# A change to a kernel

A Trainium2 kernel in raw Bass for eight cores. Each change is traced through the code before it is run; then its result is given, and at the end why.

## The inputs

From the reference program:

~~~python
kernel_name = 'mk_macaron_d1_jaxref_4096_d1529a'
def setup_inputs(seed: int = 0):
    np.random.seed(seed)
    _w = jnp.asarray
    def _L0_attn_setup():
        import jax, jax.numpy as jnp
        import numpy as np
        BH = 32
        BW = 32
        key = jax.random.key(seed)
        k1, k2, k3, k4 = jax.random.split(key, 4)
        B, S, K, N = (2, 2048, 4096, 4096)
        data = jax.random.normal(k1, (B, S, K), dtype=jnp.float32)
        weight = jax.random.normal(k2, (N, K), dtype=jnp.float32) * 0.02
        bias = jax.random.normal(k3, (N,), dtype=jnp.float32) * 0.02
        Nb, Kb = (N // BH, K // BW)
        block_on = jax.random.uniform(k4, (Nb, Kb)) < 0.3
        mask = jnp.repeat(jnp.repeat(block_on, BH, axis=0), BW, axis=1).astype(jnp.int32)
        return {'data': data, 'mask': mask, 'weight': weight, 'bias': bias}
    _L0_attn_in = _L0_attn_setup()
    def _L0_ffn_setup():
        import jax, jax.numpy as jnp
        import numpy as np
        O, G, GS = (4096, 32, 128)
        I = G * GS
        B, S = (2, 2048)
        key = jax.random.key(seed)
        k1, k2, k3, k4, k5 = jax.random.split(key, 5)
        x = jax.random.normal(k1, (B, S, I), dtype=jnp.float32)
        qweight = jax.random.randint(k2, (O, G, GS), 0, 16, dtype=jnp.int32)
        scales = jax.random.uniform(k3, (O, G, 1), dtype=jnp.float32) * 0.05 + 0.001
        scaled_zeros = jax.random.normal(k4, (O, G, 1), dtype=jnp.float32) * 0.05
        bias = jax.random.normal(k5, (O,), dtype=jnp.float32) * 0.02
        return {'x': x, 'qweight': qweight, 'scales': scales, 'scaled_zeros': scaled_zeros, 'bias': bias}
    _L0_ffn_in = _L0_ffn_setup()
    _d = {
        "L0_attn_data": _L0_attn_in["data"],
        "L0_attn_mask": _L0_attn_in["mask"],
        "L0_attn_weight": _L0_attn_in["weight"],
        "L0_attn_bias": _L0_attn_in["bias"],
        "L0_ffn_qweight": _L0_ffn_in["qweight"],
        "L0_ffn_scales": _L0_ffn_in["scales"],
        "L0_ffn_scaled_zeros": _L0_ffn_in["scaled_zeros"],
        "L0_ffn_bias": _L0_ffn_in["bias"],
    }
    _x0 = _d["L0_attn_data"]
    _d["L0_attn_data"] = jax.random.normal(jax.random.fold_in(jax.random.key(seed), 1), (4, 2048, 4096), dtype=_x0.dtype)
    del _x0
    return _d
~~~

## The kernel

This version passes the check below.

~~~python
import ml_dtypes
import numpy as np
from contextlib import ExitStack
import concourse.bass as bass
import concourse.mybir as mybir
from concourse.bass_utils import run_bass_kernel_spmd
F32 = mybir.dt.float32
BF16 = mybir.dt.bfloat16
I16 = mybir.dt.int16
I32 = mybir.dt.int32
I8 = mybir.dt.int8
AF = mybir.ActivationFunctionType
ALU = mybir.AluOpType
AX = mybir.AxisListType
D = 4096
TOK = 1024
EPS = 1e-5
NB = 8
NS = 8
NG = 4
NGRP = 3 * NS * NG
NMASK = 64
WTILES = 256
def w_slot(i):
    return i % 3 if i < 16 else (i - 16) % 6
def w_uses(i):
    return len([k for k in range(i + 1) if w_slot(k) == w_slot(i)])
def w_before(i):
    return max([k for k in range(i) if w_slot(k) == w_slot(i)], default=-1)
def by_act(l, k):
    return k < (2 if l else 1)
def copied_by_act(l, t, k):
    return k >= 2 if l else t < 7
def pieces(l, t, k, which):
    return len([1 for n in range(32 * l + 4 * t + k + 1) if which(n // 32, n // 4 % 8, n % 4)])
def tr_bank(l, t, k):
    if l == 0:
        return 4 + k if t < 4 else t + k % (8 - t)
    return k + t if t < 2 else 4 + k
def tr_before(l, t, k):
    b = tr_bank(l, t, k)
    before = [(u, m) for u in range(t + 1) for m in range(4) if (u, m) < (t, k) and tr_bank(l, u, m) == b]
    return before[-1] if before else None
def tr_last(l, b):
    last = [(u, m) for u in range(8) for m in range(4) if tr_bank(l, u, m) == b]
    return last[-1] if last else None
def build_nc():
    nc = bass.Bass("TRN2", target_bir_lowering=False, dynamic_dma_scratch_size=256)
    x_in = nc.dram_tensor("x_in", [TOK, D], F32, kind="ExternalInput").ap()
    qd = nc.dram_tensor("qd", [NS * NG * 4, 128, 1024], I16, kind="ExternalInput").ap()
    wd = nc.dram_tensor("wd", [WTILES, 128, 512], F32, kind="ExternalInput").ap()
    md = nc.dram_tensor("md", [128, 128 * 256], I32, kind="ExternalInput").ap()
    sd = nc.dram_tensor("sd", [32, D], F32, kind="ExternalInput")
    zd = nc.dram_tensor("zd", [32, D], F32, kind="ExternalInput")
    fb = nc.dram_tensor("fb", [1, D], F32, kind="ExternalInput")
    ab = nc.dram_tensor("ab", [1, D], F32, kind="ExternalInput")
    idn = nc.dram_tensor("idn", [128, 128], BF16, kind="ExternalInput").ap()
    y = nc.dram_tensor("y", [TOK, D], F32, kind="ExternalOutput").ap()
    st = ExitStack()
    E = st.enter_context
    R = E(nc.sbuf_tensor("R", [128, NB * D], F32))
    xnT = E(nc.sbuf_tensor("xnT", [128, NB * D], BF16))
    ring = [E(nc.sbuf_tensor(f"ring{i}", [128, 4096], BF16)) for i in range(2)]
    bias_sb = E(nc.sbuf_tensor("bias_sb", [128, 256], F32))
    stats = E(nc.sbuf_tensor("stats", [128, NB * 48], F32))
    idn_sb = E(nc.sbuf_tensor("idn_sb", [128, 128], BF16))
    bm = E(nc.sbuf_tensor("bm", [128, 128], BF16))
    mv = E(nc.sbuf_tensor("mv", [128, 2 * NB], F32))
    istd = E(nc.sbuf_tensor("istd", [128, NB], F32))
    nmi = E(nc.sbuf_tensor("nmi", [128, NB], F32))
    stU = ExitStack()
    S4 = stU.enter_context(nc.sbuf_tensor("S4", [128, 512], F32))
    zf = stU.enter_context(nc.sbuf_tensor("zf", [128, 512], F32))
    Z4 = stU.enter_context(nc.sbuf_tensor("Z4", [128, 512], BF16))
    bmsum = stU.enter_context(nc.sbuf_tensor("bmsum", [128, 128], F32))
    stU.close()
    wst = [E(nc.sbuf_tensor(f"wst{i}", [128, 512], F32)) for i in range(3)]
    stX = ExitStack()
    xnp = [stX.enter_context(nc.sbuf_tensor(f"xnp{i}", [128, 1024], BF16)) for i in range(3)]
    stX.close()
    stM = ExitStack()
    mk = [stM.enter_context(nc.sbuf_tensor(f"mk{i}", [128, 512], I32)) for i in range(3)]
    stM.close()
    wst += [E(nc.sbuf_tensor(f"wst{i}", [128, 512], F32)) for i in range(3, 6)]
    ps = [E(nc.psum_tensor(f"ps{t}", [128, 512], F32)) for t in range(NB)]
    def sem(name):
        return E(nc.semaphore(name))
    s_x = [[sem(f"x_in{t}_{h}") for h in range(2)] for t in range(NB)]
    s_q = [[sem(f"q_in{r}_{c}") for c in range(4)] for r in range(2)]
    s_S = sem("S_in")
    s_zf = sem("zf_in")
    s_b = sem("bias_in")
    s_m = [sem(f"mask_in{i}") for i in range(3)]
    s_wt = [sem(f"wt_in{i}") for i in range(6)]
    s_id = sem("idn_in")
    s_y = sem("y_out")
    p_acc = sem("pe_slab_of_block")
    p_free = sem("pe_chunk_read")
    p_tr = sem("pe_piece_transposed")
    v_prod = sem("v_q_times_scale")
    v_w = sem("v_chunk_dequantized")
    v_wm = sem("v_tile_masked")
    v_ev = sem("v_accumulated")
    v_te = sem("v_piece_copied")
    v_bn = sem("v_bnstats")
    v_agg = sem("v_aggregated")
    v_eps = sem("v_eps")
    v_rcp = sem("v_reciprocal")
    v_neg = sem("v_negmean")
    v_mr = sem("v_mask_summed")
    v_bm = sem("v_blockmask")
    a_istd = sem("a_istd")
    a_nmi = sem("a_nmi")
    a_xn = sem("a_piece")
    a_te = sem("a_piece_copied")
    a_z = sem("a_zeros")
    g_xn = sem("g_piece")
    g_half = sem("g_bias_halved")
    g_b = sem("g_bias")
    def Rap(t, c, n):
        return R[:, t * D + c:t * D + c + n]
    def chunk(G, c):
        return ring[G % 2][:, 1024 * c:1024 * (c + 1)]
    def dq_no(G):
        return G + 1 if G < 32 else 32 if G < 64 else G - 31
    def z_no(l, s):
        return s + 1 if l == 0 else 9 + s
    def block_done(eng, l, s, t):
        if t == 7:
            eng.wait_ge(p_free, 16 * (8 * l + s + 1))
        else:
            eng.wait_ge(p_acc, 7 * (8 * l + s) + t + 1)
    def copied(eng, l, t, k):
        if copied_by_act(l, t, k):
            eng.wait_ge(a_te, pieces(l, t, k, copied_by_act))
        else:
            eng.wait_ge(v_te, pieces(l, t, k, lambda *a: not copied_by_act(*a)))
    def normalized(eng, l, t, k):
        if by_act(l, k):
            eng.wait_ge(a_xn, pieces(l, t, k, lambda a, b, c: by_act(a, c)))
        else:
            eng.wait_ge(g_xn, pieces(l, t, k, lambda a, b, c: not by_act(a, c)))
    def sync_program(sy):
        def load_scales(l, s):
            if l or s:
                sy.wait_ge(v_w, 4 * dq_no(32 * l + 4 * s - 1))
            if l == 2 and s == 0:
                sy.wait_ge(v_wm, WTILES)
            sy.dma_start(out=S4[:], in_=bass.AP(sd, 512 * s, [[D, 32], [0, 4], [1, 512]])).then_inc(s_S, 16)
        def load_zeros(l, s):
            if l or s:
                sy.wait_ge(a_z, z_no(l, s) - 1)
            if l == 2 and s == 0:
                sy.wait_ge(v_wm, WTILES)
            sy.dma_start(out=zf[:], in_=bass.AP(zd, 512 * s, [[D, 32], [0, 4], [1, 512]])).then_inc(s_zf, 16)
        def load_q(G):
            for c in range(4):
                if G >= 2:
                    sy.wait_ge(p_free, 4 * (G - 2) + c + 1)
                sy.dma_start(out=chunk(G, c).bitcast(I16),
                             in_=qd[4 * (G % 32) + c]).then_inc(s_q[G % 2][c], 16)
        def load_wt(G):
            for i in range(8 * (G - 32), 8 * (G - 32) + 8):
                if i < 3:
                    sy.wait_ge(v_w, 4 * 32)
                    sy.wait_ge(v_bm, 1)
                elif 16 <= i < 22 and w_slot(i) >= 3:
                    sy.wait_ge(p_tr, 64)
                else:
                    sy.wait_ge(v_wm, w_before(i) + 1)
                sy.dma_start(out=wst[w_slot(i)][:], in_=wd[i]).then_inc(s_wt[w_slot(i)], 16)
        def load_bias(l, s, h):
            n = 16 * l + 2 * s + h
            if n:
                sy.wait_ge(g_b, 8 * n)
            b = ab if l == 1 else fb
            sy.dma_start(out=bias_sb[:],
                         in_=bass.AP(b, 512 * s + 256 * h, [[0, 128], [1, 256]])).then_inc(s_b, 16)
        def load_x(t):
            for h in range(2):
                sy.dma_start(out=Rap(t, 2048 * h, 2048),
                             in_=x_in[128 * t:128 * (t + 1), 2048 * h:2048 * (h + 1)]).then_inc(s_x[t][h], 16)
        sy.dma_start(out=idn_sb[:], in_=idn).then_inc(s_id, 16)
        load_scales(0, 0)
        load_zeros(0, 0)
        load_q(0)
        load_x(0)
        load_q(1)
        for t in range(1, NB):
            load_x(t)
        load_bias(0, 0, 0)
        load_zeros(0, 1)
        for G in range(2, NGRP):
            l, s, g = G // 32, (G // 4) % 8, G % 4
            if l != 1 and g == 0:
                load_scales(l, s)
                if l == 2 and s == 0:
                    load_zeros(l, s)
            if l == 1:
                load_wt(G)
            else:
                load_q(G)
            if g % 2 == 0:
                load_bias(l, s, g // 2)
            if l != 1 and g == 1 and s < 7:
                load_zeros(l, s + 1)
    def scalar_program(sc):
        def normalize(l, t):
            n = 8 * l + t + 1
            sc.wait_ge(v_rcp, n)
            sc.activation(istd[:, t:t + 1], mv[:, 2 * t + 1:2 * t + 2], AF.Sqrt).then_inc(a_istd, 1)
            sc.wait_ge(a_istd, n)
            sc.wait_ge(v_neg, n)
            sc.activation(nmi[:, t:t + 1], mv[:, 2 * t:2 * t + 1], AF.Identity,
                          scale=istd[:, t:t + 1]).then_inc(a_nmi, 1)
            sc.wait_ge(a_nmi, n)
            if t == 0 and l == 1:
                sc.wait_ge(v_mr, NMASK)
            if t == 0 and l == 2:
                sc.wait_ge(v_wm, WTILES)
            for k in range(4):
                if not by_act(l, k):
                    continue
                i = 32 * l + 4 * t + k
                if i >= 3:
                    sc.wait_ge(p_tr, i - 2)
                sc.activation(xnp[i % 3][:], Rap(t, 1024 * k, 1024), AF.Identity,
                              scale=istd[:, t:t + 1], bias=nmi[:, t:t + 1]).then_inc(a_xn, 1)
        def copy_transposed(l, t):
            for k in range(4):
                if not copied_by_act(l, t, k):
                    continue
                sc.wait_ge(p_tr, 32 * l + 4 * t + k + 1)
                sc.activation(xnT[:, t * D + 1024 * k:t * D + 1024 * (k + 1)],
                              ps[tr_bank(l, t, k)][:].bitcast(BF16), AF.Identity).then_inc(a_te, 1)
        def cast_zeros(l, s):
            sc.wait_ge(s_zf, 16 * z_no(l, s))
            if s:
                sc.wait_ge(v_w, 4 * dq_no(32 * l + 4 * s - 1))
            sc.activation(Z4[:], zf[:], AF.Identity).then_inc(a_z, 1)
        def load_mask(m):
            if m >= 3:
                sc.wait_ge(v_mr, m - 2)
            else:
                sc.wait_ge(p_tr, 32)
            sc.dma_start(out=mk[m % 3][:], in_=md[:, 512 * m:512 * (m + 1)]).then_inc(s_m[m % 3], 16)
        def store(s, t):
            sc.wait_ge(v_ev, 8 * (16 + s) + t + 1)
            sc.dma_start(out=y[128 * t:128 * (t + 1), 512 * s:512 * (s + 1)],
                         in_=Rap(t, 512 * s, 512)).then_inc(s_y, 16)
        for l in range(3):
            if l != 1:
                cast_zeros(l, 0)
            for t in range(NB):
                normalize(l, t)
                if l == 0:
                    copy_transposed(l, t)
                elif t:
                    copy_transposed(l, t - 1)
            if l:
                copy_transposed(l, 7)
            for s in range(NS):
                if l == 0:
                    for m in range(9 * s - 2 if s else 0, min(9 * s + 7, NMASK)):
                        load_mask(m)
                if l != 1 and s < 7:
                    cast_zeros(l, s + 1)
                if l == 2:
                    for t in range(NB):
                        store(s, t)
        sc.wait_ge(s_y, 16 * NS * NB)
    def gpsimd_program(g):
        def normalize(l, t):
            g.wait_ge(a_nmi, 8 * l + t + 1)
            if t == 0 and l == 1:
                g.wait_ge(v_mr, NMASK)
            if t == 0 and l == 2:
                g.wait_ge(v_wm, WTILES)
            for k in range(4):
                if by_act(l, k):
                    continue
                i = 32 * l + 4 * t + k
                if i >= 3:
                    g.wait_ge(p_tr, i - 2)
                g.tensor_scalar(xnp[i % 3][:], Rap(t, 1024 * k, 1024), istd[:, t:t + 1],
                                nmi[:, t:t + 1], ALU.mult, ALU.add).then_inc(g_xn, 1)
        def add_bias(l, s, h):
            g.wait_ge(s_b, 16 * (16 * l + 2 * s + h + 1))
            if l != 1:
                g.tensor_scalar_mul(bias_sb[:], bias_sb[:], 0.5).then_inc(g_half, 1)
                g.wait_ge(g_half, (16 if l == 2 else 0) + 2 * s + h + 1)
            for t in range(NB):
                if s == 0:
                    normalized(g, l, t, 1 if l else 0)
                    normalized(g, l, t, 3)
                r = Rap(t, 512 * s + 256 * h, 256)
                g.tensor_tensor(r, bias_sb[:], r, ALU.add).then_inc(g_b, 1)
        for l in range(3):
            for t in range(NB):
                normalize(l, t)
            for s in range(NS):
                for h in range(2):
                    add_bias(l, s, h)
    def vector_program(v):
        def dequantize(G, c):
            l, s = G // 32, (G // 4) % 8
            n = 4 * (dq_no(G) - 1) + c
            v.wait_ge(s_q[G % 2][c], 16 * ((dq_no(G) - 1) // 2 + 1))
            v.wait_ge(s_S, 16 * z_no(l, s))
            w = chunk(G, c)
            v.tensor_tensor(w.rearrange("p (a b) -> p a b", a=2),
                            w.bitcast(I16).rearrange("p (a b) -> p a b", a=2),
                            bass.AP(S4, 0, [[512, 128], [0, 2], [1, 512]]), ALU.mult).then_inc(v_prod, 1)
            v.wait_ge(v_prod, n + 1)
            v.wait_ge(a_z, z_no(l, s))
            v.tensor_tensor(w.rearrange("p (a b) -> p a b", a=2),
                            w.rearrange("p (a b) -> p a b", a=2),
                            bass.AP(Z4, 0, [[512, 128], [0, 2], [1, 512]]), ALU.add).then_inc(v_w, 1)
        def mask_weights(G, c):
            v.wait_ge(p_free, 4 * (G - 2) + c + 1)
            for h in range(2):
                i = 8 * (G - 32) + 2 * c + h
                v.wait_ge(s_wt[w_slot(i)], 16 * w_uses(i))
                if i == 0:
                    v.wait_ge(v_bm, 1)
                w = ring[G % 2][:, 1024 * c + 512 * h:1024 * c + 512 * (h + 1)]
                v.tensor_tensor(w.rearrange("p (a b) -> p a b", a=4),
                                wst[w_slot(i)][:].rearrange("p (a b) -> p a b", a=4),
                                bass.AP(bm, 0, [[128, 128], [0, 4], [1, 128]]), ALU.mult).then_inc(v_wm, 1)
        def prepare(G, c):
            if 32 <= G < 64:
                mask_weights(G, c)
            else:
                dequantize(G, c)
        def accumulate(l, s, t):
            block_done(v, l, s, t)
            v.wait_ge(g_b, 16 * (8 * l + s) + 8 + t + 1)
            r = Rap(t, 512 * s, 512)
            if l == 1:
                v.tensor_tensor(r, ps[t][:], r, ALU.add).then_inc(v_ev, 1)
            else:
                v.scalar_tensor_tensor(r, ps[t][:], 0.5, r, ALU.mult, ALU.add).then_inc(v_ev, 1)
        def slab_stats(l, s, t):
            if l:
                v.wait_ge(v_ev, 8 * (8 * (l - 1) + s) + t + 1)
                if s == 0:
                    v.wait_ge(v_agg, 8 * (l - 1) + t + 1)
            else:
                v.wait_ge(s_x[t][s // 4], 16)
            v.bn_stats(stats[:, 48 * t + 6 * s:48 * t + 6 * s + 6], Rap(t, 512 * s, 512)).then_inc(v_bn, 1)
        def finish_stats(l, t, bn):
            n = 8 * l + t + 1
            v.wait_ge(v_bn, bn)
            if l:
                v.wait_ge(a_nmi, n - 8)
            v.bn_aggr(mv[:, 2 * t:2 * t + 2], stats[:, 48 * t:48 * t + 48]).then_inc(v_agg, 1)
            v.wait_ge(v_agg, n)
            v.tensor_scalar_add(mv[:, 2 * t + 1:2 * t + 2], mv[:, 2 * t + 1:2 * t + 2], EPS).then_inc(v_eps, 1)
            v.tensor_scalar_mul(mv[:, 2 * t:2 * t + 1], mv[:, 2 * t:2 * t + 1], -1.0).then_inc(v_neg, 1)
            v.wait_ge(v_eps, n)
            v.reciprocal(mv[:, 2 * t + 1:2 * t + 2], mv[:, 2 * t + 1:2 * t + 2]).then_inc(v_rcp, 1)
        def sum_mask(m):
            v.wait_ge(s_m[m % 3], 16 * (m // 3 + 1))
            v.tensor_reduce(bmsum[:, 2 * m:2 * m + 2], mk[m % 3][:].rearrange("p (a b) -> p a b", a=2),
                            AX.X, ALU.add).then_inc(v_mr, 1)
        def mask_share(s, g):
            first = 9 * s - 5 + (4 if g == 2 else 0)
            return max(first, 0), min(max(first + (5 if g == 2 else 4), 0), NMASK)
        def block_mask():
            v.wait_ge(v_mr, NMASK)
            v.tensor_single_scalar(bm[:], bmsum[:], 0.0, ALU.is_gt).then_inc(v_bm, 1)
        def copy_transposed(l, t):
            for k in range(4):
                if copied_by_act(l, t, k):
                    continue
                v.wait_ge(p_tr, 32 * l + 4 * t + k + 1)
                v.tensor_copy(xnT[:, t * D + 1024 * k:t * D + 1024 * (k + 1)],
                              ps[tr_bank(l, t, k)][:].bitcast(BF16)).then_inc(v_te, 1)
        for c in range(4):
            dequantize(0, c)
        for t in range(NB):
            for s in range(NS):
                slab_stats(0, s, t)
            finish_stats(0, t, 8 * (t + 1))
            if t == 0:
                for c in range(4):
                    dequantize(1, c)
        copy_transposed(0, 7)
        for l in range(3):
            for s in range(NS):
                for g in range(3):
                    G = 32 * l + 4 * s + g
                    for c in range(4):
                        if s and l < 2 and (g == 0 or c % 2 == 0):
                            slab_stats(l + 1, s - 1, c if g == 0 else 2 * g + 2 + c // 2)
                        if s or g:
                            prepare(G + 1, c)
                    if l == 0 and g:
                        for m in range(*mask_share(s, g)):
                            sum_mask(m)
                        if s == 7 and g == 2:
                            block_mask()
                G = 32 * l + 4 * s + 3
                if s < 7:
                    for t in range(NB):
                        accumulate(l, s, t)
                        if t < 4:
                            prepare(G + 1, t)
                elif l < 2:
                    for t in range(NB):
                        accumulate(l, s, t)
                        slab_stats(l + 1, s, t)
                        finish_stats(l + 1, t, 64 * (l + 1) + 56 + t + 1)
                        if 1 <= t < 3:
                            prepare(G + 1, 2 * t - 2)
                            prepare(G + 1, 2 * t - 1)
                        if t in (5, 6):
                            copy_transposed(l + 1, t - 5)
                    for t in range(2, NB):
                        copy_transposed(l + 1, t)
                        if 3 <= t < 5:
                            prepare(G + 2, 2 * t - 6)
                            prepare(G + 2, 2 * t - 5)
                else:
                    for t in range(NB):
                        accumulate(l, s, t)
    def tensor_program(te):
        def weights_ready(G, c):
            if 32 <= G < 64:
                te.wait_ge(v_wm, 8 * (G - 32) + 2 * c + 2)
            else:
                te.wait_ge(v_w, 4 * (dq_no(G) - 1) + c + 1)
        def transpose_piece(l, t, k):
            i = 32 * l + 4 * t + k
            normalized(te, l, t, k)
            b = tr_bank(l, t, k)
            if tr_before(l, t, k):
                copied(te, l, *tr_before(l, t, k))
            elif l:
                te.wait_ge(v_ev, 8 * (8 * l - 1) + b + 1)
            for j in range(8):
                ins = te.matmul(ps[b][:].bitcast(BF16)[:, 128 * j:128 * (j + 1)],
                                xnp[i % 3][:, 128 * j:128 * (j + 1)], idn_sb[:],
                                start=True, stop=True, is_transpose=True)
            ins.then_inc(p_tr, 1)
        def block(G, t, tr=None):
            l, s, g = G // 32, (G // 4) % 8, G % 4
            if g == 0 and G:
                te.wait_ge(v_ev, 8 * (8 * l + s - 1) + t + 1)
            if g == 0 and s == 0:
                for k in range(4):
                    copied(te, l, t, k)
                if tr_last(l, t):
                    copied(te, l, *tr_last(l, t))
            for kk in range(8):
                if t == 0 and kk % 2 == 0:
                    weights_ready(G, kk // 2)
                k = 8 * g + kk
                ins = te.matmul(ps[t][:], xnT[:, t * D + 128 * k:t * D + 128 * (k + 1)],
                                ring[G % 2][:, 512 * kk:512 * (kk + 1)],
                                start=(k == 0), stop=(k == 31))
                if t == 7 and kk % 2 == 1:
                    ins.then_inc(p_free, 1)
                elif k == 31:
                    ins.then_inc(p_acc, 1)
                if tr is not None and kk % 2 == 1:
                    transpose_piece(tr[0], tr[1], kk // 2)
        te.wait_ge(s_id, 16)
        for k in range(4):
            transpose_piece(0, 0, k)
        for t in range(NB):
            block(0, t)
            if t < 7:
                for k in range(4):
                    transpose_piece(0, t + 1, k)
            block(1, t)
        for l in range(3):
            G = 32 * l
            if l:
                for t in range(4):
                    block(G, t, (l, t + 2))
                block(G + 1, 0, (l, 6))
                block(G + 1, 1, (l, 7))
                for gg, t0 in ((1, 2), (0, 4), (1, 4)):
                    for t in range(t0, t0 + 2 if t0 == 2 else NB):
                        block(G + gg, t)
            for G in range(32 * l + 2, 32 * l + 32):
                for t in range(NB):
                    block(G, t, (l + 1, t - 6) if G % 32 == 31 and t >= 6 and l < 2 else None)
    with nc.Block() as blk:
        blk.sync(sync_program)
        blk.scalar(scalar_program)
        blk.gpsimd(gpsimd_program)
        blk.vector(vector_program)
        blk.tensor(tensor_program)
    st.close()
    return nc
_CACHE = {}
def _get_nc():
    if "nc" not in _CACHE:
        _CACHE["nc"] = build_nc()
    return _CACHE["nc"]
def kernel(L0_attn_data, L0_attn_mask, L0_attn_weight, L0_attn_bias,
           L0_ffn_qweight, L0_ffn_scales, L0_ffn_scaled_zeros, L0_ffn_bias):
    def by_position(a):
        n = a.shape[0]
        return np.ascontiguousarray(a.reshape(n, 128, 32).transpose(0, 2, 1).reshape(n, D))
    def tiles(w):
        return w.reshape(128, 8, 4, 128, 32).transpose(1, 4, 3, 2, 0).reshape(8, 32, 128, 512)
    x = by_position(np.asarray(L0_attn_data, dtype=np.float32).reshape(8192, D))
    q = tiles(np.asarray(L0_ffn_qweight).reshape(D, D).astype(np.int16))
    qd = np.ascontiguousarray(q.reshape(8, 16, 2, 128, 512).transpose(0, 1, 3, 2, 4).reshape(128, 128, 1024))
    wd = np.ascontiguousarray(tiles(np.asarray(L0_attn_weight, dtype=np.float32)).reshape(256, 128, 512))
    mask = np.asarray(L0_attn_mask).astype(np.int8).reshape(128, 32, 128, 32)
    md = np.ascontiguousarray(mask.transpose(2, 0, 1, 3)).reshape(128, 128 * 1024).view(np.int32)
    sd = by_position(np.asarray(L0_ffn_scales, dtype=np.float32).reshape(D, 32).T)
    zd = by_position(np.asarray(L0_ffn_scaled_zeros, dtype=np.float32).reshape(D, 32).T)
    fb = by_position(np.asarray(L0_ffn_bias, dtype=np.float32).reshape(1, D))
    ab = by_position(np.asarray(L0_attn_bias, dtype=np.float32).reshape(1, D))
    idn = np.eye(128).astype(ml_dtypes.bfloat16)
    common = {"idn": idn, "qd": qd, "wd": wd, "md": md, "sd": sd, "zd": zd, "fb": fb, "ab": ab}
    in_maps = [dict(common, x_in=np.ascontiguousarray(x[TOK * c:TOK * (c + 1)]))
               for c in range(8)]
    nc = _get_nc()
    res = run_bass_kernel_spmd(nc, in_maps, core_ids=list(range(8)))
    out = np.concatenate([np.asarray(res.results[c]["y"]) for c in range(8)], axis=0)
    out = out.reshape(8192, 32, 128).transpose(0, 2, 1).reshape(4, 2048, D)
    return np.ascontiguousarray(out).astype(np.float32)
~~~

## The check

Each version is built for the chip and then run in the instruction-level simulator with its race detector on. The run must end, and the outputs must be finite and agree with the reference within bounds. A version can fail by a data race, a semaphore race, a deadlock, NaN or inf, wrong values, a read of memory that it has not written, or a refusal by the build. The simulator fills memory that was never written with NaN and refuses most reads of bytes that still belong to an earlier tile.

## Change 1, to the kernel above

~~~diff
--- before.py
+++ after.py
@@ -30,19 +30,27 @@
 def by_act(l, k):
     return k < (2 if l else 1)
 def copied_by_act(l, t, k):
-    return k >= 2 if l else t < 7
+    return k == 1 if l else t < 7
+def by_dma(l, t, k):
+    return l > 0 and k >= 2
+def by_pe(l, t, k):
+    return not by_dma(l, t, k)
+def copied_by_dve(l, t, k):
+    return by_pe(l, t, k) and not copied_by_act(l, t, k)
+def dma_uses(n, slot):
+    return len([m for m in range(n + 1) if m % 3 == slot and by_dma(m // 32, m // 4 % 8, m % 4)])
 def pieces(l, t, k, which):
     return len([1 for n in range(32 * l + 4 * t + k + 1) if which(n // 32, n // 4 % 8, n % 4)])
 def tr_bank(l, t, k):
     if l == 0:
         return 4 + k if t < 4 else t + k % (8 - t)
-    return k + t if t < 2 else 4 + k
+    return 2 * t + k if t < 2 else 4 + 2 * (t % 2) + k
 def tr_before(l, t, k):
     b = tr_bank(l, t, k)
-    before = [(u, m) for u in range(t + 1) for m in range(4) if (u, m) < (t, k) and tr_bank(l, u, m) == b]
+    before = [(u, m) for u in range(t + 1) for m in range(4) if (u, m) < (t, k) and by_pe(l, u, m) and tr_bank(l, u, m) == b]
     return before[-1] if before else None
 def tr_last(l, b):
-    last = [(u, m) for u in range(8) for m in range(4) if tr_bank(l, u, m) == b]
+    last = [(u, m) for u in range(8) for m in range(4) if by_pe(l, u, m) and tr_bank(l, u, m) == b]
     return last[-1] if last else None
 def build_nc():
     nc = bass.Bass("TRN2", target_bir_lowering=False, dynamic_dma_scratch_size=256)
@@ -93,6 +101,7 @@
     s_m = [sem(f"mask_in{i}") for i in range(3)]
     s_wt = [sem(f"wt_in{i}") for i in range(6)]
     s_id = sem("idn_in")
+    s_xt = [sem(f"xn_transposed{i}") for i in range(3)]
     s_y = sem("y_out")
     p_acc = sem("pe_slab_of_block")
     p_free = sem("pe_chunk_read")
@@ -131,10 +140,19 @@
         else:
             eng.wait_ge(p_acc, 7 * (8 * l + s) + t + 1)
     def copied(eng, l, t, k):
-        if copied_by_act(l, t, k):
+        i = 32 * l + 4 * t + k
+        if by_dma(l, t, k):
+            eng.wait_ge(s_xt[i % 3], 16 * dma_uses(i, i % 3))
+        elif copied_by_act(l, t, k):
             eng.wait_ge(a_te, pieces(l, t, k, copied_by_act))
         else:
-            eng.wait_ge(v_te, pieces(l, t, k, lambda *a: not copied_by_act(*a)))
+            eng.wait_ge(v_te, pieces(l, t, k, copied_by_dve))
+    def left_staging(eng, i):
+        l, t, k = i // 32, i // 4 % 8, i % 4
+        if by_dma(l, t, k):
+            eng.wait_ge(s_xt[i % 3], 16 * dma_uses(i, i % 3))
+        else:
+            eng.wait_ge(p_tr, pieces(l, t, k, by_pe))
     def normalized(eng, l, t, k):
         if by_act(l, k):
             eng.wait_ge(a_xn, pieces(l, t, k, lambda a, b, c: by_act(a, c)))
@@ -159,13 +177,13 @@
                     sy.wait_ge(p_free, 4 * (G - 2) + c + 1)
                 sy.dma_start(out=chunk(G, c).bitcast(I16),
                              in_=qd[4 * (G % 32) + c]).then_inc(s_q[G % 2][c], 16)
-        def load_wt(G):
-            for i in range(8 * (G - 32), 8 * (G - 32) + 8):
+        def load_wt(first, last):
+            for i in range(first, last):
                 if i < 3:
                     sy.wait_ge(v_w, 4 * 32)
                     sy.wait_ge(v_bm, 1)
                 elif 16 <= i < 22 and w_slot(i) >= 3:
-                    sy.wait_ge(p_tr, 64)
+                    left_staging(sy, 61 + (w_slot(i) - 3 - 61) % 3)
                 else:
                     sy.wait_ge(v_wm, w_before(i) + 1)
                 sy.dma_start(out=wst[w_slot(i)][:], in_=wd[i]).then_inc(s_wt[w_slot(i)], 16)
@@ -176,6 +194,12 @@
             b = ab if l == 1 else fb
             sy.dma_start(out=bias_sb[:],
                          in_=bass.AP(b, 512 * s + 256 * h, [[0, 128], [1, 256]])).then_inc(s_b, 16)
+        def transpose_pieces(l, t):
+            for k in range(2, 4):
+                i = 32 * l + 4 * t + k
+                normalized(sy, l, t, k)
+                dst = bass.AP(xnT, t * D + 1024 * k, [[NB * D, 128], [128, 8], [1, 128]])
+                sy.dma_start(out=dst, in_=xnp[i % 3][:], transpose=True).then_inc(s_xt[i % 3], 16)
         def load_x(t):
             for h in range(2):
                 sy.dma_start(out=Rap(t, 2048 * h, 2048),
@@ -196,10 +220,23 @@
                 load_scales(l, s)
                 if l == 2 and s == 0:
                     load_zeros(l, s)
-            if l == 1:
-                load_wt(G)
+            if G % 32 == 1:
+                transpose_pieces(l, 0)
+                transpose_pieces(l, 1)
+            if G == 33:
+                load_wt(8, 11)
+                for t in range(2, 7):
+                    transpose_pieces(l, t)
+                load_wt(11, 13)
+                transpose_pieces(l, 7)
+                load_wt(13, 16)
+            elif l == 1:
+                load_wt(8 * (G - 32), 8 * (G - 32) + 8)
             else:
                 load_q(G)
+            if G == 65:
+                for t in range(2, NB):
+                    transpose_pieces(l, t)
             if g % 2 == 0:
                 load_bias(l, s, g // 2)
             if l != 1 and g == 1 and s < 7:
@@ -223,14 +260,14 @@
                     continue
                 i = 32 * l + 4 * t + k
                 if i >= 3:
-                    sc.wait_ge(p_tr, i - 2)
+                    left_staging(sc, i - 3)
                 sc.activation(xnp[i % 3][:], Rap(t, 1024 * k, 1024), AF.Identity,
                               scale=istd[:, t:t + 1], bias=nmi[:, t:t + 1]).then_inc(a_xn, 1)
         def copy_transposed(l, t):
             for k in range(4):
                 if not copied_by_act(l, t, k):
                     continue
-                sc.wait_ge(p_tr, 32 * l + 4 * t + k + 1)
+                sc.wait_ge(p_tr, pieces(l, t, k, by_pe))
                 sc.activation(xnT[:, t * D + 1024 * k:t * D + 1024 * (k + 1)],
                               ps[tr_bank(l, t, k)][:].bitcast(BF16), AF.Identity).then_inc(a_te, 1)
         def cast_zeros(l, s):
@@ -281,7 +318,7 @@
                     continue
                 i = 32 * l + 4 * t + k
                 if i >= 3:
-                    g.wait_ge(p_tr, i - 2)
+                    left_staging(g, i - 3)
                 g.tensor_scalar(xnp[i % 3][:], Rap(t, 1024 * k, 1024), istd[:, t:t + 1],
                                 nmi[:, t:t + 1], ALU.mult, ALU.add).then_inc(g_xn, 1)
         def add_bias(l, s, h):
@@ -371,9 +408,9 @@
             v.tensor_single_scalar(bm[:], bmsum[:], 0.0, ALU.is_gt).then_inc(v_bm, 1)
         def copy_transposed(l, t):
             for k in range(4):
-                if copied_by_act(l, t, k):
+                if not copied_by_dve(l, t, k):
                     continue
-                v.wait_ge(p_tr, 32 * l + 4 * t + k + 1)
+                v.wait_ge(p_tr, pieces(l, t, k, by_pe))
                 v.tensor_copy(xnT[:, t * D + 1024 * k:t * D + 1024 * (k + 1)],
                               ps[tr_bank(l, t, k)][:].bitcast(BF16)).then_inc(v_te, 1)
         for c in range(4):
@@ -414,13 +451,13 @@
                         if 1 <= t < 3:
                             prepare(G + 1, 2 * t - 2)
                             prepare(G + 1, 2 * t - 1)
-                        if t in (5, 6):
-                            copy_transposed(l + 1, t - 5)
-                    for t in range(2, NB):
+                        if t >= 4:
+                            copy_transposed(l + 1, t - 4)
+                    for t in range(4, NB):
+                        if t < 6:
+                            prepare(G + 2, 2 * t - 8)
+                            prepare(G + 2, 2 * t - 7)
                         copy_transposed(l + 1, t)
-                        if 3 <= t < 5:
-                            prepare(G + 2, 2 * t - 6)
-                            prepare(G + 2, 2 * t - 5)
                 else:
                     for t in range(NB):
                         accumulate(l, s, t)
@@ -463,8 +500,8 @@
                     ins.then_inc(p_free, 1)
                 elif k == 31:
                     ins.then_inc(p_acc, 1)
-                if tr is not None and kk % 2 == 1:
-                    transpose_piece(tr[0], tr[1], kk // 2)
+                if tr is not None and kk % 4 == 3:
+                    transpose_piece(tr[0], tr[1], kk // 4)
         te.wait_ge(s_id, 16)
         for k in range(4):
             transpose_piece(0, 0, k)
~~~

### Trace

1. Hunks in order.
 - Helpers: for l>0, pieces k=2,3 go to `by_dma`, ACT copies k=1 and DVE copies k=0. `tr_bank` for l>0 gives banks 0–3 for t<2, then 4–7. `tr_before` and `tr_last` skip DMA pieces.
 - `s_xt[3]` is added.
 - `copied` gains a DMA branch. `left_staging` is new.
 - `load_wt(first, last)`: the wait for slots 3–5 becomes `left_staging`.
 - `transpose_pieces` is new on sync, reading `xnp[i % 3]` and writing `xnT`.
 - The sync main loop interleaves these transposes with weight loads at G=33 and with loads at G=65.
 - ACT and GpSimd staging waits and the `p_tr` counts are rewritten.
 - DVE copies and `prepare(G + 2, ..)` are reordered.
 - PE transposes only two pieces per block, at `kk % 4 == 3`.

2. Counts. Layer 0 gives p_tr 32, and each later t adds 2. PE order for layer 1 is (1,0),(1,1) in blocks (31,6),(31,7), then (1,2)..(1,5) in block(32,0..3), then (1,6),(1,7) in block(33,0),(33,1). This is ascending, so `pieces(.., by_pe)` matches. DVE's v_te is 4 after layer 0, then one per t; ACT's a_te is 28, then one per t. Both match program order.

3. Staging overlay. `xnp[j]` shares bytes with `wst[3+j]`. For slot 3 the expression gives 61+(-61)%3 = 63, for slot 4 it gives 61, and for slot 5 it gives 62. Residues 0, 1, 2 agree with `xnp[i % 3]`, and these are the last uses in layer 1. Closed.

4. Does a DMA transpose overwrite `xnT` that PE still reads? `normalized(sy, l, t, k)` waits for g_xn, which follows a_nmi, finish_stats and `accumulate(l-1,7,t)`, which waited for the last matmul of block t. PE's last read of row t precedes the write. On the read side, block(G,t) with g=0, s=0 calls `copied` for k=2,3, which needs the full multiple of 16 on `s_xt`. Each slot's next transpose comes only after the staging buffer has been refilled, and that waits on the previous count, so each semaphore has one DMA in flight. No race.

5. Operands. The source is bf16 [128,1024]; the destination keeps 128 partitions with [128,8],[1,128] inside the row. All transposes issue from SP, a legal HWDGE queue, so there is one transposing stream, and the Trainium skill's DMA page warns of two in flight at once. The bytes, `out[p, j, q] = in[q, 128j+p]`, would match the PE form. How the builder reads a 3-D transposed destination is not printed.

6. Banks. Blocks 31,6 and 31,7 transpose into 0,1 and 2,3 while accumulating in 6 and 7. Blocks (32,0..3) and (33,0..1) accumulate in 0–3 and transpose into 4–7. First uses wait v_ev for the bank; reuse waits `copied` of t-2. No overlap.

7. Liveness, first trips. DVE at t=4 copies (1,0,0), whose transpose sits in block(31,6) and needs only row 0's statistics. At t=6 it copies (1,2,0), from block(32,0) kk=3; that needs v_ev 61 for bank 4, v_wm 4, and the copies of row 0. All come earlier. At t=7 it copies (1,3,0), bank 6, v_ev 63, already reached. Sync's transposes of rows 0 and 1 need GpSimd pieces 35 and 39, which wait p_tr for (1,0,0) and (1,1,0). These advance.

8. Middle trip, sync at G=33. After rows 0 and 1 it runs
 `load_wt(8, 11)`, then `for t in range(2, 7): transpose_pieces(l, t)`, then `load_wt(11, 13)`.
 Tiles 8, 9, 10 need v_wm 6, 7, 8, reached at DVE t=2. Rows 2 to 6 are then all issued before tile 11 is loaded. Can row 6 be issued without tile 11?

9. For row 6, k=3: i = 32+24+3 = 59. `normalized(sy,1,6,3)` waits for GpSimd to produce piece 59. GpSimd does `left_staging(g, 56)`. Piece 56 has l=1, t=14%8=6, k=0, so it is by PE: p_tr >= 32+12+1 = 45. That is PE's transpose of (1,6,0).

10. Where does PE issue it? `block(G + 1, 0, (l, 6))` with G=32 is block(33,0). Its loop has `if t == 0 and kk % 2 == 0: weights_ready(G, kk // 2)`, and the transpose comes after the matmul at kk=3. So at kk=2, PE must first pass `weights_ready(33, 1)`: v_wm >= 8*1 + 2*1 + 2 = 12.

11. v_wm 12 needs tiles 0 to 11 masked. DVE's `prepare(33,1)` handles i=10 and i=11; tile 11 uses slot 2 with `w_uses(11)` = 4 (tiles 2,5,8,11), so it waits s_wt[2] >= 64. The fourth increment comes only from the load of tile 11, in `load_wt(11, 13)`. G=32 loaded 0 to 7 only, and no other call loads 11. Sync is an in-order program, and the preceding transpose sits behind its own wait.

12. The cycle: PE at block(33,0) kk=2 waits for DVE's mask of tile 11; DVE waits for sync's load of tile 11; sync waits for GpSimd's piece 59; GpSimd waits for p_tr 45 from PE at kk=3 of the same block. Is there another path to p_tr 45? The pieces before it end at (1,5,1), giving 44, in block(32,3). No other PE instruction increments p_tr before then.

13. Could DVE's order loosen this? It reaches `prepare(33,1)` before `copy_transposed(1,4)`, and PE's (1,6,0) also needs that copy for bank 4, since `tr_before` gives (4,0). This is a second edge into the same stall, again behind tile 11. In the old code all of `load_wt(33)` ran without transposes between its tiles, so the edge is new.

14. Remaining places. At G=65 the sync order is `load_q(65)` first, then rows 2–7, so PE's weights for chunk 1 are issued before the transposes; `dequantize` of 65 does not wait on rows 2–7. Layer 2 does not show this cycle, but is not reached.

15. Weighing. The cycle in step 12 depends on program order and semaphore counts alone, so every schedule stops there. The transposed operand form in step 5 is a smaller risk that the build might refuse. Races and counts checked above close. The forecast is a deadlock in layer 1 with v_wm short of 12.

Verdict before the run: it deadlocks (chance of passing: 4 in 100).

### Result

The version deadlocked.

~~~text
DeadlockException: Deadlock detected!
simulate(): machine quiescent with 5 timeline(s) still parked — deadlock:
  Core 0: PE waits for DVE, DVE waits for SP, SP waits for PL, PL waits for PE.
  Core 0: PE is stuck at I-8932 (EventSemaphore, just before kernel.py:496): v_tile_masked (Sem146) is 11 and must be >= 12. DVE I-4175 (TensorTensor, kernel.py:364) would add 1, but comes 1 instruction after I-4174, where DVE is stuck; 244 more instructions would add to it.
  Core 0: DVE is stuck at I-4174 (EventSemaphore, just before kernel.py:364): wt_in2 (Sem132) is 48 and must be >= 64. SP I-428 (DMACopy, kernel.py:189) would add 16, but comes 3 instructions after I-425, where SP is stuck; 41 more instructions would add to it.
  Core 0: SP is stuck at I-425 (EventSemaphore, just before kernel.py:202): g_piece (Sem161) is 37 and must be >= 38. PL I-2222 (TensorScalarPtr, kernel.py:322) would add 1, but comes 1 instruction after I-2221, where PL is stuck; 18 more instructions would add to it.
  Core 0: PL is stuck at I-2221 (EventSemaphore, just before kernel.py:322): pe_piece_transposed (Sem143) is 44 and must be >= 45. PE I-8944 (Matmult, kernel.py:479) would add 1, but comes 12 instructions after I-8932, where PE is stuck; 19 more instructions would add to it.
  Core 0: ACT is stuck at I-1666 (EventSemaphore, just before kernel.py:264): pe_piece_transposed (Sem143) is 44 and must be >= 46. PE I-8944 (Matmult, kernel.py:479) would add 1, but comes 12 instructions after I-8932, where PE is stuck; 19 more instructions would add to it.
~~~

## Trying a fix

Step 12 found this cycle: v_tile_masked 11 of 12, wt_in2 48 of 64, g_piece 37 of 38, pe_piece_transposed 44 of 45. Tile 11 must precede row 6. Row 7 repeats the slip: PE's (1,7,0) follows weights_ready(33, 3), so tiles 13 to 15 must precede it.

~~~diff
--- before.py
+++ after.py
@@ -226,9 +226,9 @@
             if G == 33:
                 load_wt(8, 11)
-                for t in range(2, 7):
+                for t in range(2, 6):
                     transpose_pieces(l, t)
-                load_wt(11, 13)
-                transpose_pieces(l, 7)
-                load_wt(13, 16)
+                load_wt(11, 16)
+                for t in range(6, NB):
+                    transpose_pieces(l, t)
             elif l == 1:
                 load_wt(8 * (G - 32), 8 * (G - 32) + 8)
~~~

Rows 2 to 5 need only PE's blocks of G=32. Tiles 11 to 15 wait for v_wm 9 to 13; DVE gets there needing copies only up to (1,4,0), so no wait reaches row 6 or 7. Buffers and counts stay the same. The remaining risk is what the deadlock hid: the values written by the three-dimensional transposed destination, and layer 2, whose order at G=65 loads the weights first. Passing is likely. Chance of passing: 82 in 100.

The patched version passed the check.

The run confirms the order for `G == 33`: the check passed, layer 2 included; no chip ran it. The patch cures the fault and keeps the DMA transposes. It gives up the interleaving after row 5: row 6 now queues behind tiles 12 to 15, which its pieces do not need. The forecast's "order at G=65 loads the weights first" is false: rows 0 and 1 come before `load_q(65)`. The row 7 change was not tested alone.

## Why change 1 failed

The rule comes from program order and semaphore counts: on one in-order queue, work that waits must not stand ahead of the load that its producer needs. In the original kernel the same order of PE's blocks was safe, because SP issued no transposes between weight loads. A chip would hang likewise (not run); the Trainium skill's hang page lists unsatisfiable semaphore waits.

The trace in hindsight. The forecast of a deadlock was right, and steps 8 to 12 decided it. Step 13's second edge is real too: the patched version keeps `prepare(33, 1)` before `copy_transposed(1, 4)`, and tile 11 now loads ahead of row 6.

Step 7's "needs only row 0's statistics" leaves out at least two waits: `transpose_piece` also waits v_ev >= 57 for bank 0, and ACT waits v_mr first. Both are met by the time DVE finishes those statistics. Step 14's "`load_q(65)` first" is false: `if G % 32 == 1` issues rows 0 and 1 before it. Its claim that `dequantize` of 65 does not wait on rows 2–7 holds only for that function's own waits: in DVE's program `prepare(65, 0)` follows `copy_transposed(2, 3)`, and `prepare(65, 2)` follows `copy_transposed(2, 4)`. Layer 2 is still free of the cycle, because `load_q(65)` waits only for `p_free` of G=63 and stands ahead of rows 2 to 7. None of these alters the cycle in layer 1. Step 5's doubt is settled for the check: the transposed destination built, and the patched version's outputs agree with the reference.

To carry over. When DMA work is threaded between loads on one in-order queue, trace each wait of the inserted work back to its producer, and check that the producer does not need a load queued behind it.
